# A change to a kernel

A Trainium2 kernel in Tile for eight cores. Each change is traced through the code before it is run; then its result is given, and at the end why.

## The inputs

From the reference program:

~~~python
kernel_name = 'mk_seq_postln_d1_jaxref_r8_92af12'
~~~

The reference program's inputs, by name, type and shape, before any split over the cores:

~~~text
L0_attn_x: bfloat16 [8, 1024, 128]
L0_attn_gamma: bfloat16 [128]
L0_attn_beta: bfloat16 [128]
L0_attn_f_in_w: bfloat16 [512, 128]
L0_attn_f_conv_w: bfloat16 [256, 1, 4]
L0_attn_f_conv_b: bfloat16 [256]
L0_attn_f_xproj_w: bfloat16 [40, 256]
L0_attn_f_dt_w: bfloat16 [256, 8]
L0_attn_f_dt_b: bfloat16 [256]
L0_attn_f_A_log: bfloat16 [256, 16]
L0_attn_f_D: bfloat16 [256]
L0_attn_f_out_w: bfloat16 [128, 256]
L0_attn_b_in_w: bfloat16 [512, 128]
L0_attn_b_conv_w: bfloat16 [256, 1, 4]
L0_attn_b_conv_b: bfloat16 [256]
L0_attn_b_xproj_w: bfloat16 [40, 256]
L0_attn_b_dt_w: bfloat16 [256, 8]
L0_attn_b_dt_b: bfloat16 [256]
L0_attn_b_A_log: bfloat16 [256, 16]
L0_attn_b_D: bfloat16 [256]
L0_attn_b_out_w: bfloat16 [128, 256]
L0_ffn_Wg: bfloat16 [128, 8]
L0_ffn_bg: bfloat16 [8]
L0_ffn_W0: bfloat16 [8, 128, 512]
L0_ffn_b0: bfloat16 [8, 512]
L0_ffn_W1: bfloat16 [8, 128, 512]
L0_ffn_b1: bfloat16 [8, 512]
L0_ffn_W2: bfloat16 [8, 512, 128]
L0_ffn_b2: bfloat16 [8, 128]
~~~

## The kernel

This version passes the check below.

~~~python
import concourse.bass as bass
import concourse.tile as tile
from concourse import mybir
F32 = mybir.dt.float32
BF = mybir.dt.bfloat16
HF = mybir.dt.float16
ACT = mybir.ActivationFunctionType
ALU = mybir.AluOpType
AX = mybir.AxisListType
EPS = 1e-5
T = 1024
K = 512
def input_shard_spec():
    return {"L0_attn_x": (("core_a", "core_b", "hbm"), None, None)}
def kernel(tc, ins, outs):
    nc = tc.nc
    out = outs[0]
    x = ins["L0_attn_x"]
    dirs = ("f", "b")
    def P_(d, name):
        return ins["L0_attn_%s_%s" % (d, name)]
    with (
        tc.sbuf_pool(name="const", bufs=1) as cp,
        tc.tile_pool(name="dram", bufs=1, space=bass.MemoryType.DRAM) as dp,
    ):
        ps_ctx = tc.psum_pool(name="ps", bufs=1)
        pp = ps_ctx.__enter__()
        mm_ctx = tc.psum_pool(name="psm", bufs=1)
        cur = [mm_ctx.__enter__(), dict(tag="mm", bufs=2)]
        def mmt(shape, dtype, name):
            return cur[0].tile(shape, dtype, name=name, **cur[1])
        psq_ctx = tc.psum_pool(name="psq", bufs=1)
        pq = psq_ctx.__enter__()
        X = [cp.tile([128, 4, 128], BF, name="X%d" % q) for q in range(2)]
        xv = x[0].rearrange("(q p c) d -> q p c d", p=128, c=4)
        inw, cw, xpw, dtw, alog, outw, vec, rows = {}, {}, {}, {}, {}, {}, {}, {}
        vlist = {"f": [("gamma", ins["L0_attn_gamma"][:].rearrange("(h p) -> h p", h=1), 1),
                       ("beta", ins["L0_attn_beta"][:].rearrange("(h p) -> h p", h=1), 1)],
                 "b": [("b0", ins["L0_ffn_b0"][:].rearrange("e (c p) -> (e c) p", p=128), 32),
                       ("b1", ins["L0_ffn_b1"][:].rearrange("e (c p) -> (e c) p", p=128), 32)]}
        for d in dirs:
            for nm in ("conv_b", "dt_b", "D"):
                vlist[d].append((d + nm, P_(d, nm)[:].rearrange("(h p) -> h p", h=2), 2))
            NV = sum(n for _, _, n in vlist[d])
            vec[d] = cp.tile([NV, 128], BF, name="vec" + d)
            r0 = 0
            for nm, ap, n in vlist[d]:
                rows[nm] = (d, r0)
                r0 += n
            inw[d] = cp.tile([128, 4, 128], BF, name="inw" + d)
            cw[d] = cp.tile([128, 2, 4], BF, name="cw" + d)
            xpw[d] = cp.tile([40, 256], BF, name="xpw" + d)
            dtw[d] = cp.tile([128, 2, 8], BF, name="dtw" + d)
            alog[d] = cp.tile([128, 2, 16], BF, name="alog" + d)
            outw[d] = cp.tile([128, 256], BF, name="outw" + d)
        Wg = cp.tile([128, 8], BF, name="Wg")
        bgB = cp.tile([128, 8], BF, name="bgB")
        b2 = cp.tile([8, 128], BF, name="b2")
        def ld(eng, what, d=None, part=0):
            if what == "X":
                eng.dma_start(out=X[d][:], in_=xv[d])
            elif what == "inw":
                eng.dma_start(out=inw[d][:], in_=P_(d, "in_w")[:, :].rearrange("(c p) k -> p c k", p=128))
            elif what == "cw":
                eng.dma_start(out=cw[d][:], in_=P_(d, "conv_w")[:, 0, :].rearrange("(h p) j -> p h j", p=128))
            elif what == "xpw":
                eng.dma_start(out=xpw[d][:], in_=P_(d, "xproj_w")[:, :])
            elif what == "dtw":
                eng.dma_start(out=dtw[d][:], in_=P_(d, "dt_w")[:, :].rearrange("(h p) r -> p h r", p=128))
            elif what == "alog":
                eng.dma_start(out=alog[d][:], in_=P_(d, "A_log")[:, :].rearrange("(h p) n -> p h n", p=128))
            elif what == "outw":
                eng.dma_start(out=outw[d][:], in_=P_(d, "out_w")[:, :])
            elif what == "vec":
                for nm, ap, n in (vlist[d][:2] if part == 0 else vlist[d][2:]):
                    r0 = rows[nm][1]
                    eng.dma_start(out=vec[d][r0:r0 + n, :], in_=ap)
        EN = mybir.EngineType
        ms = tc.manual_schedule(engines={EN.PE, EN.Activation, EN.DVE, EN.Pool})
        ms.__enter__()
        sp = tc.manual_schedule()
        sp.__enter__()
        epsb = cp.tile([128, 1], F32, name="epsb")
        nc.vector.memset(epsb[:], EPS)
        scr = cp.tile([128, 1], F32, name="scr")
        ld(nc.sync, "X", 0)
        ld(nc.scalar, "cw", "f")
        nc.scalar.activation(out=scr[:], in_=epsb[:], func=ACT.Sqrt)
        ld(nc.sync, "inw", "f")
        ld(nc.sync, "vec", "f", 0)
        ld(nc.sync, "vec", "f", 1)
        ld(nc.sync, "cw", "b")
        ld(nc.sync, "xpw", "f")
        ld(nc.sync, "dtw", "f")
        ld(nc.sync, "inw", "b")
        ld(nc.sync, "X", 1)
        ld(nc.sync, "alog", "f")
        ld(nc.sync, "alog", "b")
        ld(nc.sync, "outw", "f")
        ld(nc.sync, "vec", "b", 0)
        ld(nc.sync, "vec", "b", 1)
        ld(nc.sync, "xpw", "b")
        ld(nc.sync, "dtw", "b")
        ld(nc.sync, "outw", "b")
        nc.sync.dma_start(out=Wg[:], in_=ins["L0_ffn_Wg"][:, :])
        nc.sync.dma_start(out=bgB[:], in_=ins["L0_ffn_bg"][:].unsqueeze(0).to_broadcast([128, 8]))
        nc.sync.dma_start(out=b2[:], in_=ins["L0_ffn_b2"][:, :])
        Wg32 = cp.tile([128, 8], F32, name="Wg32")
        W0 = cp.tile([128, 8, 512], BF, name="W0")
        W1 = cp.tile([128, 8, 512], BF, name="W1")
        W2 = cp.tile([128, 8, 4, 128], BF, name="W2")
        ones = cp.tile([128, 128], BF, name="ones")
        nc.vector.memset(ones[:], 1.0)
        mhalf = cp.tile([128, 8], F32, name="mhalf")
        nc.vector.memset(mhalf[:], -0.5)
        ident = cp.tile([128, 128], BF, name="ident")
        nc.gpsimd.affine_select(out=ident[:], in_=ones[:], pattern=[[-1, 128]], compare_op=ALU.is_equal,
                                fill=0.0, base=0, channel_multiplier=1)
        warm = pq.tile([128, 512], F32, name="warm", tag="Q1")
        def heat(n):
            for _ in range(n):
                nc.tensor.matmul(warm[:, 0:128], lhsT=ones[:], rhs=ones[:], start=True, stop=True)
        heat(30)
        ident32 = cp.tile([128, 128], F32, name="ident32")
        identh = cp.tile([128, 128], HF, name="identh")
        nc.vector.tensor_copy(out=identh[:], in_=ident[:])
        nc.vector.tensor_copy(out=ident32[:], in_=ident[:])
        xhi = cp.tile([128, T + 6], HF, name="xhi")
        xlo = cp.tile([128, T + 6], HF, name="xlo")
        for t in (xhi, xlo):
            nc.gpsimd.memset(t[:, 0:3], 0.0)
            nc.gpsimd.memset(t[:, T + 3:T + 6], 0.0)
        r = cp.tile([128, 8, 128], F32, name="r")
        vecT, aneg, dgD, outwT, chi, clo, zwT, xpT, dtT, hst = {}, {}, {}, {}, {}, {}, {}, {}, {}, {}
        c_dram = {(d, q): dp.tile([16, K], HF, name="cd%s%d" % (d, q)) for d in dirs for q in range(2)}
        u32, sz, dt, duT, BT = {}, {}, {}, {}, {}
        def col(nm, i=0):
            d, r0 = rows[nm]
            return vecT[d][:, r0 + i:r0 + i + 1]
        scan_ctx = tc.sbuf_pool(name="scan", bufs=2)
        wp = scan_ctx.__enter__()
        psw, wts = {}, {}
        def w_vec(d, vps):
            n = vec[d].shape[0]
            nc.tensor.transpose(vps[:, 0:n], vec[d][:], ident[0:n, 0:n])
        def w_vev(d, vps):
            n = vec[d].shape[0]
            vecT[d] = cp.tile([128, n], F32, name="vecT" + d)
            nc.vector.tensor_copy(out=vecT[d][:], in_=vps[:, 0:n])
        def w_alloc(d):
            chi[d] = wp.tile([128, 2, 4, 128], HF, name="chi", bufs=2)
            clo[d] = wp.tile([128, 2, 4, 128], BF, name="clo", bufs=2)
            zwT[d] = wp.tile([128, 2, 128], BF, name="zwT", bufs=2)
            xpT[d] = wp.tile([128, 2, 96], F32, name="xpT", bufs=2)
            dtT[d] = wp.tile([8, 2, 128], HF, name="dtT", bufs=2)
            aneg[d] = cp.tile([128, 2, 16], F32, name="aneg" + d)
            dgD[d] = cp.tile([128, 2, 128], F32, name="dgD" + d)
            outwT[d] = cp.tile([128, 2, 128], HF, name="owT" + d)
            hst[d] = cp.tile([128, 16, 2], F32, name="hst" + d)
        dgs = {}
        def w_dg(d, h):
            dg = dgs[(d, h)] = wp.tile([128, 4, 128], BF, name="dg", tag="a", bufs=16)
            nc.gpsimd.affine_select(out=dg[:], in_=cw[d][:, h, :].unsqueeze(2).to_broadcast([128, 4, 128]), pattern=[[0, 4], [-1, 128]],
                                    compare_op=ALU.is_equal, fill=0.0, base=0, channel_multiplier=1)
        def w_psw(d, h, ps):
            psw[(d, h)] = ps
            nc.tensor.matmul(ps[:], lhsT=inw[d][:, h, :], rhs=dgs[(d, h)][:].rearrange("p a b -> p (a b)"), start=True, stop=True)
        def w_chi(d, h):
            nc.scalar.copy(out=chi[d][:, h, :, :].rearrange("p a b -> p (a b)"), in_=psw[(d, h)][:])
        def w_clo(d, h):
            nc.vector.tensor_tensor(out=clo[d][:, h, :, :].rearrange("p a b -> p (a b)"), in0=psw[(d, h)][:],
                                    in1=chi[d][:, h, :, :].rearrange("p a b -> p (a b)"), op=ALU.subtract)
        def w_tr(d, wt):
            wts[d] = wt
            for h in range(2):
                nc.tensor.transpose(wt[:, h * 128:(h + 1) * 128], inw[d][:, 2 + h, :], ident[:])
            for h in range(2):
                nc.tensor.transpose(wt[:, 512 + h * 40:552 + h * 40], xpw[d][:, h * 128:(h + 1) * 128], ident[0:40, 0:40])
            for h in range(2):
                nc.tensor.transpose(wt[0:8, 640 + h * 128:768 + h * 128], dtw[d][:, h, :], ident[:])
        def w_ev(d):
            wt = wts[d]
            tx = wt[:, 512:592].rearrange("p (h a) -> p h a", h=2)
            nc.scalar.copy(out=xpT[d][:, :, 0:8], in_=tx[:, :, 0:8])
            nc.scalar.copy(out=xpT[d][:, :, 32:96].rearrange("p h (a b) -> p h a b", a=2)[:, :, :, 0:16],
                           in_=tx[:, :, 8:40].rearrange("p h (a b) -> p h a b", a=2))
            nc.scalar.copy(out=dtT[d][:].rearrange("p h k -> p (h k)"), in_=wt[0:8, 640:896])
            nc.scalar.copy(out=zwT[d][:].rearrange("p h k -> p (h k)"), in_=wt[:, 0:256])
        def w_aneg(d):
            nc.scalar.activation(out=aneg[d][:], in_=alog[d][:], func=ACT.Exp)
            nc.scalar.activation(out=aneg[d][:], in_=aneg[d][:], func=ACT.Copy, scale=-1.0)
        def w_out(d, wo):
            for h in range(2):
                nc.tensor.transpose(wo[:, h * 128:(h + 1) * 128], outw[d][:, h * 128:(h + 1) * 128], ident[:])
        def w_oev(d, wo):
            nc.scalar.copy(out=outwT[d][:].rearrange("p h k -> p (h k)"), in_=wo)
        def w_misc(d):
            for h in range(2):
                nc.vector.tensor_scalar_mul(dgD[d][:, h, :], ident32[:], col(d + "D", h))
        lns, mv_, xh_, tp_ = {}, {}, {}, {}
        def ln_stat(q):
            st = wp.tile([128, 4, 6], F32, name="st", bufs=2)
            mv = mv_[q] = wp.tile([128, 4, 2], F32, name="mv", bufs=2)
            for c in range(4):
                nc.vector.bn_stats(out=st[:, c, :], in_=X[q][:, c, :])
            for c in range(4):
                nc.vector.bn_aggr(out=mv[:, c, :], in_=st[:, c, :])
            rstd = lns[q] = wp.tile([128, 4], F32, name="rstd", bufs=2)
            if q == 0:
                nc.scalar.activation(out=rstd[:], in_=mv[:, :, 1], func=ACT.Sqrt, bias=epsb[:])
            else:
                nc.vector.tensor_scalar_add(rstd[:], mv[:, :, 1], EPS)
                nc.gpsimd.tensor_tensor(out=rstd[:], in0=rstd[:], in1=mhalf[:, 0:4], op=ALU.pow)
        def ln_xh(q):
            xh = xh_[q] = wp.tile([128, 4, 128], F32, name="xh", bufs=1)
            for c in range(4):
                nc.vector.tensor_scalar(out=xh[:, c, :], in0=X[q][:, c, :], scalar1=mv_[q][:, c, 0:1], scalar2=lns[q][:, c:c + 1],
                                        op0=ALU.subtract, op1=ALU.mult)
        def ln_tp(q, tp):
            tp_[q] = tp
            for c in range(4):
                nc.tensor.transpose(tp[:, c, :], xh_[q][:, c, :], ident32[:])
        x32s = {}
        def ln_ev(q, part):
            sl = slice(3 + q * K, 3 + q * K + K)
            if part == 0:
                nc.scalar.activation(out=xhi[:, sl].rearrange("k (p c) -> k c p", c=4), in_=tp_[q][:], func=ACT.Identity,
                                     scale=col("gamma"), bias=col("beta"))
                return
            ln_xlo(q, ln_x32(q))
        def ln_x32(q):
            x32 = wp.tile([128, K], F32, name="x32", bufs=1)
            nc.vector.tensor_scalar(out=x32[:].rearrange("k (p c) -> k c p", c=4), in0=tp_[q][:],
                                    scalar1=col("gamma"), scalar2=col("beta"), op0=ALU.mult, op1=ALU.add)
            return x32
        def ln_xlo(q, x32):
            sl = slice(3 + q * K, 3 + q * K + K)
            nc.vector.tensor_sub(out=xlo[:, sl], in0=x32[:], in1=xhi[:, sl])
        def res2(q):
            nc.gpsimd.tensor_scalar_mul(r[:, q * 4:q * 4 + 4, :], X[q][:], 2.0)
        pend = []
        have = dict(c=0, b=0, d=0)
        def z_mm(d, q, h, ps):
            for k, xt in enumerate((xhi, xlo)):
                nc.tensor.matmul(ps[:], lhsT=zwT[d][:, h, :], rhs=xt[:, 3 + q * K:3 + q * K + K], start=(k == 0), stop=(k == 1))
        def zproj(d, q):
            sz[(d, q)] = wp.tile([128, 2, K], F32, name="sz", bufs=3)
            pz = [mmt([128, 512], F32, "psz") for _ in range(2)]
            for h in range(2):
                z_mm(d, q, h, pz[h])
            yield 2
            for h in range(2):
                nc.scalar.copy(out=sz[(d, q)][:, h, :], in_=pz[h][:])
            pend.append(sz[(d, q)])
        def prep_b():
            vps = mmt([128, 128], BF, "vps")
            w_vec("b", vps)
            wt = mmt([128, 896], BF, "wt")
            w_tr("b", wt)
            yield 2
            w_vev("b", vps)
            w_ev("b")
            yield 0
            wo = mmt([128, 2, 256], BF, "wo")
            for k, d in enumerate(dirs):
                w_out(d, wo[:, k, :])
            yield 1
            for k, d in enumerate(dirs):
                w_oev(d, wo[:, k, :])
            w_misc("b")
            w_aneg("b")
        def s_alloc(d, q):
            key = (d, q)
            u32[key] = wp.tile([128, 2, K], F32, name="u32", bufs=2)
            dt[key] = wp.tile([128, 2, K], F32, name="dt", bufs=2)
            duT[key] = wp.tile([128, 4, 256], HF, name="duT", bufs=2)
            BT[key] = wp.tile([128, 4, 16], F32, name="BT", bufs=3)
        def s_conv(d, q, h, ps, part):
            k = 0
            for wt, xt in ((chi, xhi), (clo, xhi), (chi, xlo)):
                for j in range(4):
                    o = 3 + q * K + (j - 3 if d == "f" else 3 - j)
                    if k in part:
                        nc.tensor.matmul(ps[:], lhsT=wt[d][:, h, j, :], rhs=xt[:, o:o + K], start=(k == 0), stop=(k == 11))
                    k += 1
        def s_u(d, q, h, ps):
            nc.scalar.activation(out=u32[(d, q)][:, h, :], in_=ps[:], func=ACT.Silu, bias=col(d + "conv_b", h))
        def s_psx(d, q, ps, hs=(0, 1)):
            for h in hs:
                nc.tensor.matmul(ps[:], lhsT=xpT[d][:, h, :], rhs=u32[(d, q)][:, h, :], start=(h == 0), stop=(h == 1))
        def s_xev(d, q, ps, bt=dict(tag="x32", bufs=1)):
            xr = wp.tile([8, K], HF, name="xr", tag="xh", bufs=1)
            bc = wp.tile([96, K], HF, name="bc", **bt)
            nc.scalar.copy(out=xr[:], in_=ps[0:8, :])
            nc.scalar.copy(out=bc[:], in_=ps[:])
            nc.sync.dma_start(out=c_dram[(d, q)][:], in_=bc[64:80, :])
            return xr, bc
        def s_dt(d, q, h, ps):
            nc.scalar.activation(out=dt[(d, q)][:, h, :], in_=ps[:], func=ACT.Softplus, bias=col(d + "dt_b", h))
        def s_pb(d, q, pb, bc):
            for c in range(4):
                nc.tensor.transpose(pb[:, c, :], bc[32:48, c * 128:(c + 1) * 128], identh[32:48, 32:48])
        def s_du(d, q, h, du):
            nc.vector.tensor_mul(out=du[:, h, :], in0=dt[(d, q)][:, h, :], in1=u32[(d, q)][:, h, :])
        def s_pt(h, du, pt):
            for c in range(4):
                nc.tensor.matmul(pt[:, c, :], lhsT=du[:, h, c * 128:(c + 1) * 128], rhs=identh[:], start=True, stop=True)
        def stage(d, q):
            key = (d, q)
            s_alloc(d, q)
            pu = []
            for h in range(2):
                ps = mmt([128, 512], F32, "psu")
                pu.append(ps)
                s_conv(d, q, h, ps, range(0, 6))
                yield 1 + h
                s_conv(d, q, h, ps, range(6, 12))
                yield 1 + h
            for h in range(2):
                s_u(d, q, h, pu[h])
            while pend:
                t = pend.pop()
                nc.scalar.activation(out=t[:], in_=t[:], func=ACT.Silu)
            yield 0
            ps = mmt([96, K], F32, "psx")
            for hs in ((0,), (1,)):
                s_psx(d, q, ps, hs)
                yield 1
            xr, bc = s_xev(d, q, ps)
            have["c"] += 1
            yield 0
            pd = []
            for h in range(2):
                ps2 = mmt([128, K], F32, "psd")
                pd.append(ps2)
                nc.tensor.matmul(ps2[:], lhsT=dtT[d][:, h, :], rhs=xr[:], start=True, stop=True)
            yield 2
            for h in range(2):
                s_dt(d, q, h, pd[h])
            yield 0
            pb = mmt([128, 4, 16], HF, "pb")
            s_pb(d, q, pb, bc)
            du = wp.tile([128, 2, K], HF, name="du", bufs=1)
            for h in range(2):
                s_du(d, q, h, du)
            nc.vector.tensor_copy(out=BT[key][:], in_=pb[:])
            have["b"] += 1
            yield 0
            pts = []
            for h in range(2):
                pt = mmt([128, 4, 128], F32, "pt")
                pts.append(pt)
                s_pt(h, du, pt)
            yield 2
            for h in range(2):
                nc.scalar.copy(out=duT[key][:, :, h * 128:(h + 1) * 128], in_=pts[h][:])
            have["d"] += 1
            yield 0
        def run(g):
            for _ in g:
                pass
        def norm(wp, src, dst, n, tag, late):
            st = wp.tile([128, n, 6], F32, name="st" + tag, bufs=1)
            mv = wp.tile([128, n, 2], F32, name="mv" + tag, bufs=1)
            for c in range(n):
                nc.vector.bn_stats(out=st[:, c, :], in_=src[:, c, :])
                if c % 2:
                    yield
            for c in range(n):
                nc.vector.bn_aggr(out=mv[:, c, :], in_=st[:, c, :])
            rs = wp.tile([128, n], F32, name="rs" + tag, bufs=1)
            nc.vector.tensor_scalar_add(rs[:], mv[:, :, 1], EPS)
            nc.gpsimd.tensor_tensor(out=rs[:], in0=rs[:], in1=mhalf[:, 0:n], op=ALU.pow)
            for _ in range(4 if late else 1):
                yield
            for c in range(n):
                nc.vector.tensor_scalar(out=dst[:, c, :], in0=src[:, c, :], scalar1=mv[:, c, 0:1], scalar2=rs[:, c:c + 1],
                                        op0=ALU.subtract, op1=ALU.mult)
                if c % 2:
                    yield
        xTs, wgts, accs = {}, {}, {}
        def gating(th, gp):
            def tg(t):
                return dict(bufs=1) if gp is cp else dict(tag=t, bufs=1 if t == "dg" else 2)
            c0 = th * 4
            x1 = gp.tile([128, 4, 128], F32, name="x1%d" % th, **tg("chi"))
            yield from norm(gp, r[:, c0:c0 + 4, :], x1, 4, "a%d" % th, th == 0)
            if th == 0:
                yield
            tp = mmt([128, 4, 128], F32, "tp1")
            for c in range(4):
                nc.tensor.transpose(tp[:, c, :], x1[:, c, :], ident32[:])
            yield
            if th == 0:
                yield
            xT = xTs[th] = gp.tile([128, 4, 128], HF, name="xT%d" % th, **tg("clo"))
            nc.scalar.copy(out=xT[:], in_=tp[:])
            if th == 0:
                yield
                yield
                xlT = gp.tile([128, 4, 128], HF, name="xlT", **tg("clo"))
                nc.vector.tensor_tensor(out=xlT[:], in0=tp[:], in1=xT[:], op=ALU.subtract)
                yield
                yield
                lg = mmt([128, 4, 8], F32, "lg")
                for c in range(4):
                    for k, xt in enumerate((xT, xlT)):
                        nc.tensor.matmul(lg[:, c, :], lhsT=xt[:, c, :], rhs=Wg[:], start=(k == 0), stop=(k == 1))
            else:
                xT32 = gp.tile([128, 4, 128], F32, name="xT32%d" % th, **tg("clo"))
                nc.scalar.copy(out=xT32[:], in_=tp[:])
                yield
                yield
                lg = mmt([128, 4, 8], F32, "lg")
                for c in range(4):
                    nc.tensor.matmul(lg[:, c, :], lhsT=xT32[:, c, :], rhs=Wg32[:], start=True, stop=True)
            yield
            if th == 0:
                yield
            ls = gp.tile([128, 4, 8], F32, name="ls%d" % th, bufs=1)
            nc.vector.tensor_tensor(out=ls[:], in0=lg[:], in1=bgB[:].unsqueeze(1).to_broadcast([128, 4, 8]), op=ALU.add)
            mx = gp.tile([128, 4, 8], F32, name="mx%d" % th, bufs=1)
            rep = gp.tile([128, 4, 8], F32, name="rep%d" % th, bufs=1)
            for c in range(4):
                nc.vector.max(out=mx[:, c, :], in_=ls[:, c, :])
            yield
            sm = gp.tile([128, 4, 1], F32, name="sm%d" % th, bufs=1)
            nc.vector.tensor_tensor(out=sm[:], in0=mx[:, :, 0:1], in1=mx[:, :, 1:2], op=ALU.add)
            nc.vector.memset(mx[:, :, 2:8], 3.0e38)
            e1 = gp.tile([128, 4, 8], F32, name="e1%d" % th, bufs=1)
            nc.vector.scalar_tensor_tensor(out=e1[:], in0=ls[:], scalar=2.0, in1=sm[:].to_broadcast([128, 4, 8]),
                                           op0=ALU.mult, op1=ALU.subtract)
            for c in range(4):
                nc.vector.match_replace(out=rep[:, c, :], in_to_replace=mx[:, c, :], in_values=ls[:, c, :], imm_value=-3.0e38)
            nc.vector.tensor_tensor(out=rep[:], in0=rep[:], in1=ls[:], op=ALU.not_equal)
            yield
            for _ in range(2 if th == 0 else 0):
                yield
            nc.scalar.activation(out=e1[:], in_=e1[:], func=ACT.Tanh, scale=0.5)
            yield
            if th == 0:
                yield
            nc.vector.scalar_tensor_tensor(out=e1[:], in0=e1[:], scalar=1.0, in1=rep[:], op0=ALU.add, op1=ALU.mult)
            wgt = wgts[th] = gp.tile([128, 4, 8], F32, name="wgt%d" % th, bufs=1)
            nc.vector.tensor_scalar_mul(wgt[:], e1[:], 0.5)
            wb = gp.tile([128, 4, 8], BF, name="wb%d" % th, bufs=1)
            nc.vector.tensor_copy(out=wb[:], in_=wgt[:])
            yield
            if th == 0:
                yield
            tw = mmt([8, 4, 128], BF, "tw")
            for c in range(4):
                nc.tensor.transpose(tw[:, c, :], wb[:, c, :], ident[:])
            yield
            if th == 0:
                yield
            wT = gp.tile([8, 4, 128], BF, name="wT%d" % th, **tg("dtT"))
            nc.scalar.copy(out=wT[:], in_=tw[:])
            yield
            if th == 0:
                yield
            pb = mmt([128, 4, 128], F32, "pb")
            for c in range(4):
                nc.tensor.matmul(pb[:, c, :], lhsT=wT[:, c, :], rhs=b2[:], start=True, stop=True)
            yield
            if th == 0:
                yield
            acc = accs[th] = gp.tile([128, 4, 128], F32, name="acc%d" % th, **tg("chi"))
            nc.vector.tensor_tensor(out=acc[:], in0=pb[:], in1=x1[:], op=ALU.add)
            yield
        w_alloc("f")
        w_alloc("b")
        for h in range(2):
            w_dg("f", h)
        nc.gpsimd.memset(xpT["f"][:], 0.0)
        for h in range(2):
            w_dg("b", h)
        nc.gpsimd.memset(xpT["b"][:], 0.0)
        res2(0)
        ln_stat(0)
        pswf = [pp.tile([128, 512], F32, name="psw", tag="y%d" % h) for h in range(2)]
        for h in range(2):
            w_psw("f", h, pswf[h])
        vps = pq.tile([128, 128], BF, name="vps", tag="Q0")
        w_vec("f", vps)
        w_chi("f", 0)
        nc.vector.reciprocal(out=lns[0][:], in_=lns[0][:])
        ln_xh(0)
        w_vev("f", vps)
        heat(6)
        ln_tp(0, mmt([128, 4, 128], F32, "tp"))
        w_tr("f", pq.tile([128, 896], BF, name="wt", tag="Q0"))
        w_clo("f", 0)
        ln_ev(0, 0)
        w_chi("f", 1)
        ln_ev(0, 1)
        w_clo("f", 1)
        pswb = pq.tile([128, 2, 512], F32, name="pswb", tag="Q1")
        for h in range(2):
            w_psw("b", h, pswb[:, h, :])
        key = ("f", 0)
        s_alloc("f", 0)
        pu = [mmt([128, 512], F32, "psu"), mmt([128, 512], F32, "psu")]
        for h in range(2):
            s_conv("f", 0, h, pu[h], range(12))
        w_ev("f")
        w_chi("b", 0)
        w_chi("b", 1)
        ln_stat(1)
        s_u("f", 0, 0, pu[0])
        w_clo("b", 0)
        w_clo("b", 1)
        res2(1)
        ln_xh(1)
        w_misc("f")
        s_u("f", 0, 1, pu[1])
        nc.scalar.activation(out=scr[:], in_=ident32[:, 0:1], func=ACT.Softplus)
        psx = mmt([96, K], F32, "psx")
        s_psx("f", 0, psx)
        tq = pq.tile([128, 4, 128], F32, name="tq", tag="Q0")
        ln_tp(1, tq)
        xr, bc = s_xev("f", 0, psx, dict(tag="a", bufs=16))
        pd = pq.tile([128, 2, K], F32, name="pd", tag="Q1")
        for _ in range(10):
            nc.tensor.matmul(pd[:, 0, 0:128], lhsT=ones[:], rhs=ones[:], start=True, stop=True)
        for h in range(2):
            nc.tensor.matmul(pd[:, h, :], lhsT=dtT["f"][:, h, :], rhs=xr[:], start=True, stop=True)
        x32 = ln_x32(1)
        ln_ev(1, 0)
        for h in range(2):
            s_dt("f", 0, h, pd[:, h, :])
        pb = mmt([128, 4, 16], HF, "pb")
        s_pb("f", 0, pb, bc)
        nc.vector.tensor_copy(out=BT[key][:], in_=pb[:])
        sz[key] = wp.tile([128, 2, K], F32, name="sz", bufs=3)
        pz = [pp.tile([128, K], F32, name="pz", tag="y%d" % h) for h in range(2)]
        for h in range(2):
            z_mm("f", 0, h, pz[h])
        w_aneg("f")
        du = wp.tile([128, 2, K], HF, name="du", bufs=1)
        pts = []
        for h in range(2):
            s_du("f", 0, h, du)
            pt = mmt([128, 4, 128], F32, "pt")
            pts.append(pt)
            s_pt(h, du, pt)
        wm2 = pq.tile([128, 512], F32, name="warm2", tag="Q1")
        for _ in range(8):
            nc.tensor.matmul(wm2[:, 0:128], lhsT=ones[:], rhs=ones[:], start=True, stop=True)
        for h in range(2):
            nc.vector.tensor_copy(out=duT[key][:, :, h * 128:(h + 1) * 128], in_=pts[h][:])
        ln_xlo(1, x32)
        def background():
            yield from stage("f", 1)
            yield from prep_b()
            yield from zproj("f", 1)
            yield from stage("b", 1)
            yield from zproj("b", 1)
            yield from zproj("b", 0)
            yield from stage("b", 0)
            nc.sync.dma_start(out=W1[:], in_=ins["L0_ffn_W1"][:, :, :].rearrange("e p h -> p e h"))
            nc.sync.dma_start(out=W0[:], in_=ins["L0_ffn_W0"][:, :, :].rearrange("e p h -> p e h"))
            yield
            nc.sync.dma_start(out=W2[:], in_=ins["L0_ffn_W2"][:, :, :].rearrange("e (c p) k -> p e c k", p=128))
            nc.scalar.copy(out=Wg32[:], in_=Wg[:])
            yield
            while 2 not in done:
                yield
            yield from gating(1, cp)
        phases = [("f", 0, True), ("f", 1, False), ("b", 1, True), ("b", 0, False)]
        pairs = [(ph, np_) for ph in range(4) for np_ in range(8)]
        state = {}
        yps = {}
        mt = {}
        cnt = [0]
        def diag(i):
            ph, np_ = pairs[i]
            key = phases[ph][0:2]
            n = np_ * 2
            Dg = wp.tile([128, 4, 128, 2], HF, name="Dg", bufs=3)
            if i < 2 or np_ in ((1, 2, 4, 5, 6, 7) if ph < 3 else (1, 3, 4, 5, 6, 7)):
                for j in range(2):
                    nc.gpsimd.affine_select(out=Dg[:, :, :, j], in_=BT[key][:, :, n + j:n + j + 1].to_broadcast([128, 4, 128]),
                                            pattern=[[0, 4], [-1, 128]], compare_op=ALU.is_equal, fill=0.0, base=0, channel_multiplier=1)
            else:
                for c in range(4):
                    for j in range(2):
                        nc.scalar.activation(out=Dg[:, c, :, j], in_=ident[:], func=ACT.Copy, scale=BT[key][:, c, n + j:n + j + 1])
            return Dg
        def qmm(i, h, Dg):
            key = phases[pairs[i][0]][0:2]
            Q = pq.tile([128, K, 2], F32, name="Q%d" % h, tag="Q%d" % h)
            for c in range(4):
                nc.tensor.matmul(Q[:, c * 128:(c + 1) * 128, :].rearrange("p t j -> p (t j)"), lhsT=duT[key][:, c, h * 128:(h + 1) * 128],
                                 rhs=Dg[:, c, :, :].rearrange("p t j -> p (t j)"), start=True, stop=True)
            return Q
        def ymm(i, j):
            ph, np_ = pairs[i]
            key = phases[ph][0:2]
            if np_ == 0 and j == 0:
                yps[ph] = [pp.tile([128, K], F32, name="y%d" % h, tag="y%d" % h) for h in range(2)]
            for h in range(2):
                nc.tensor.matmul(yps[ph][h][:], lhsT=identh[:], rhs=mt[(i, j)][:, h, :], start=(np_ == 0 and j == 0), stop=(np_ == 7 and j == 1))
            if np_ == (5 if ph < 3 else 1):
                nc.tensor.matmul(yps[ph][j][:], lhsT=dgD[key[0]][:, j, :], rhs=u32[key][:, j, :], start=False, stop=False)
        ygs = {}
        done = set()
        pos = {}
        def finish_y(ph):
            key = phases[ph][0:2]
            yg = ygs[ph] = wp.tile([128, 2, K], HF, name="yg", bufs=1)
            for h in range(2):
                nc.vector.tensor_tensor(out=yg[:, h, :], in0=yps[ph][h][:], in1=sz[key][:, h, :], op=ALU.mult)
        def finish_o(ph, cs=(0, 1, 2, 3)):
            d, q = phases[ph][0:2]
            if cs[0] == 0:
                pos[ph] = mmt([128, 4, 128], F32, "po")
            po = pos[ph]
            ygv = ygs[ph][:].rearrange("k h (p c) -> k h c p", c=4)
            for c in cs:
                for h in range(2):
                    nc.tensor.matmul(po[:, c, :], lhsT=ygv[:, h, c, :], rhs=outwT[d][:, h, :], start=(h == 0), stop=(h == 1))
        def finish_r(ph):
            d, q = phases[ph][0:2]
            done.add(ph)
            nc.vector.tensor_tensor(out=r[:, q * 4:q * 4 + 4, :], in0=pos[ph][:], in1=r[:, q * 4:q * 4 + 4, :], op=ALU.add)
        As = {}
        def exps(i, h):
            ph, np_ = pairs[i]
            d, q = key = phases[ph][0:2]
            for j in range(2):
                n = np_ * 2 + j
                a = As[(i, h, j)] = wp.tile([128, K], F32, name="a", bufs=16)
                nc.scalar.activation(out=a[:], in_=dt[key][:, h, :], func=ACT.Exp, scale=aneg[d][:, h, n:n + 1])
        Cbs = {}
        def cload(g):
            ph, np_ = pairs[g * 2]
            key = phases[ph][0:2]
            Cbs[g] = wp.tile([128, 4, K], HF, name="Cb", bufs=2)
            nc.sync.dma_start(out=Cbs[g][:], in_=c_dram[key][np_ * 2:np_ * 2 + 4, :].unsqueeze(0).to_broadcast([128, 4, K]))
        LAG = 2
        NP = len(pairs)
        gen = background()
        live = [0]
        fin = []
        def pump(n):
            for _ in range(n):
                live[0] = next(gen, 0) or 0
        def need(what, ph):
            while have[what] < ph:
                pump(1)
        halves = (slice(0, 256), slice(256, 512))
        chunks = [(th, e, c, slice(0, 512)) for th in (1, 0) for e in range(8 if th else 7) for c in range(4)]
        chunks += [(0, 7, c, hs) for hs in halves for c in range(4)]
        NPRE = 14
        PRE = {(NP - 4, 1): (0,), (NP - 3, 0): (1, 2), (NP - 3, 1): (3,), (NP - 2, 0): (4, 5), (NP - 2, 1): (6,), (NP - 1, 0): (7, 8), (NP - 1, 1): (9, 10),
               (NP, 0): (11, 12), (NP, 1): (13,)}
        pres = {}
        PUMPS = {(NP - 6, 1): 3, (NP - 5, 0): 2, (NP - 5, 1): 1, (NP - 4, 0): 3, (NP - 4, 1): 0, (NP - 3, 0): 1, (NP - 3, 1): 1, (NP - 2, 0): 0,
                 (NP - 2, 1): 0, (NP - 1, 0): 0, (NP - 1, 1): 0, (NP, 0): 0, (NP, 1): 0}
        ex = [2]
        def exps_upto(n):
            while ex[0] < min(n, 2 * NP):
                exps(ex[0] // 2, ex[0] % 2)
                ex[0] += 1
        def up(k, ps, w):
            th, e, c, sl = chunks[k]
            nc.tensor.matmul(ps[:, sl], lhsT=w[:, e, c * 128:(c + 1) * 128], rhs=xTs[th][:].rearrange("p c k -> p (c k)")[:, sl],
                             start=True, stop=True)
        def pre(k):
            e, c = k // 4, k % 4
            if k % 2 == 0:
                pres[k // 2] = wp.tile([128, 2, 2, 512], HF, name="pre", **(dict(tag="sz", bufs=3), dict(tag="sz", bufs=3), dict(tag="u32", bufs=2),
                                       dict(tag="dt", bufs=2), dict(tag="duT", bufs=2), dict(tag="du", bufs=1), dict(tag="pre", bufs=1))[k // 2])
            t = pres[k // 2]
            pg, ph = mmt([128, 512], F32, "pg"), mmt([128, 512], F32, "ph")
            up(k, pg, W1)
            up(k, ph, W0)
            nc.scalar.activation(out=t[:, k % 2, 0, :], in_=pg[:], func=ACT.Silu, bias=col("b1", e * 4 + c))
            nc.scalar.activation(out=t[:, k % 2, 1, :], in_=ph[:], func=ACT.Identity, bias=col("b0", e * 4 + c))
        G = {}
        hgs, pys = {}, {}
        NCH = 60
        def glu(k):
            th, e, c, sl = chunks[k]
            if (th, e) not in hgs:
                hgs[(th, e)] = wp.tile([128, 4, 512], HF, name="hg", tag="H", bufs=6)
            hg = hgs[(th, e)]
            if k < NPRE:
                t = pres[k // 2]
                (nc.gpsimd if 4 <= k < 8 else nc.vector).tensor_tensor(out=hg[:, c, :], in0=t[:, k % 2, 1, :], in1=t[:, k % 2, 0, :], op=ALU.mult)
                return
            sg = wp.tile([128, 512], HF, name="sg", tag="a", bufs=16)
            nc.scalar.activation(out=sg[:, sl], in_=G[k][0][:, sl], func=ACT.Silu, bias=col("b1", e * 4 + c))
            if c == 1 and 16 <= k < 64 or (c == 0 and (e == 3 and th or 44 <= k < 48 or k >= NCH)):
                hb = wp.tile([128, 512], HF, name="hb", tag="m", bufs=5)
                nc.scalar.activation(out=hb[:, sl], in_=G[k][1][:, sl], func=ACT.Identity, bias=col("b0", e * 4 + c))
                nc.gpsimd.tensor_tensor(out=hg[:, c, sl], in0=hb[:, sl], in1=sg[:, sl], op=ALU.mult)
            else:
                nc.vector.scalar_tensor_tensor(out=hg[:, c, sl], in0=G[k][1][:, sl], scalar=col("b0", e * 4 + c), in1=sg[:, sl],
                                               op0=ALU.add, op1=ALU.mult)
        cload(0)
        Dgs = {0: diag(0)}
        hq = []
        exps(0, 0)
        exps(0, 1)
        Dgs[1] = diag(1)
        def step(i):
            if i < NP and i % 2 == 0 and i // 2 + 1 < NP // 2:
                need("c", pairs[i + 2][0])
                cload(i // 2 + 1)
            if i < NP:
                need("d", pairs[i][0])
                ph, np_ = pairs[i]
                d, q, first = phases[ph]
                Hs = [wp.tile([128, 2, K], HF, name="H", bufs=6) for j in range(2)]
            for h in range(2):
                if (i, h) == (NP - 4, 1):
                    pump(2)
                if i < NP:
                    Q = qmm(i, h, Dgs[i])
                    for j in range(2):
                        n = np_ * 2 + j
                        a = As[(i, h, j)]
                        init = 0.0 if first else hst[d][:, n, h:h + 1]
                        H = Hs[j]
                        if d == "f":
                            nc.vector.tensor_tensor_scan(out=H[:, h, :], data0=a[:], data1=Q[:, :, j], initial=init, op0=ALU.mult, op1=ALU.add)
                        else:
                            nc.vector.tensor_tensor_scan(out=H[:, h, ::-1], data0=a[:, ::-1], data1=Q[:, ::-1, j], initial=init, op0=ALU.mult, op1=ALU.add)
                if LAG <= i < NP:
                    ymm(i - LAG, h)
                elif i == NP and h == 0:
                    for j in range(4):
                        ymm(NP - 2 + j // 2, j % 2)
                    glu(0)
                    glu(1)
                    finish_y(3)
                if i < NP - 7:
                    exps_upto(2 * i + 3 + h)
                else:
                    exps_upto(min(ex[0] + 2, 2 * i + 7 + h))
                held = False
                if fin and fin[0][0] == "r":
                    finish_o(fin[0][1], (2, 3))
                    finish_r(fin.pop(0)[1])
                if h == 0 and i in (LAG + 9, LAG + 17):
                    fin.append(("o", (i - LAG) // 8 - 1))
                if fin and live[0] < 2:
                    finish_o(fin[0][1], (0, 1))
                    fin[0] = ("r", fin[0][1])
                    held = True
                if h == 0 and i == LAG + 24:
                    finish_o(2)
                if h == 1 and i == LAG + 24:
                    finish_r(2)
                if h == 0:
                    for hd, n, H in hq:
                        e = K - 1 if hd == "f" else 0
                        nc.scalar.copy(out=hst[hd][:, n, :], in_=H[:, :, e])
                    hq.clear()
                if i == NP - 1:
                    for j in range(2):
                        if h == 0:
                            mt[(i, j)] = wp.tile([128, 2, K], HF, name="m", bufs=5)
                        (nc.vector if h == 1 else nc.gpsimd).tensor_tensor(
                            out=mt[(i, j)][:, h, :], in0=Hs[j][:, h, :], in1=Cbs[i // 2][:, (np_ * 2 + j) % 4, :], op=ALU.mult)
                if h == 1:
                    if i + 2 < NP:
                        need("b", pairs[i + 2][0])
                        Dgs[i + 2] = diag(i + 2)
                    if i < NP - 1:
                        for j in range(2):
                            n = np_ * 2 + j
                            H = Hs[j]
                            if first:
                                hq.append((d, n, H))
                            m = wp.tile([128, 2, K], HF, name="m", bufs=5)
                            eng = nc.vector if cnt[0] % 16 == 15 else nc.gpsimd
                            cnt[0] += 1
                            eng.tensor_tensor(out=m[:], in0=H[:], in1=Cbs[i // 2][:, n % 4, :].unsqueeze(1).to_broadcast([128, 2, K]), op=ALU.mult)
                            mt[(i, j)] = m
                    if i < NP and i >= LAG and pairs[i - LAG][1] == 7:
                        finish_y(pairs[i - LAG][0])
                if not held:
                    pump(PUMPS.get((i, h), 1))
                for k in PRE.get((i, h), ()):
                    pre(k)
                if (i, h) == (NP, 0):
                    finish_o(3)
        for i in range(NP + 1):
            step(i)
            if i == 0:
                for h in range(2):
                    nc.vector.tensor_copy(out=sz[key][:, h, :], in_=pz[h][:])
                pend.append(sz[key])
        sp.__exit__(None, None, None)
        every, mine = {}, {}
        for th in (1,):
            every[th] = wp.tile([128, 8, 4, 128], BF, name="every%d" % th, tag="Cb")
            mine[th] = wp.tile([128, 4, 128], BF, name="mine%d" % th, tag="dtT", bufs=2)
        ov = out[:, :, :].rearrange("r (q p c) d -> q p r c d", p=128, c=4)
        psq_ctx.__exit__(None, None, None)
        psg_ctx = tc.psum_pool(name="psg", bufs=1)
        pg_ = psg_ctx.__enter__()
        def updown(k):
            G[k] = [pg_.tile([128, 512], F32, name="pg", bufs=2),
                    mmt([128, 512], F32, "ph") if k % 3 == 2 else pg_.tile([128, 512], F32, name="ph", bufs=2)]
            up(k, G[k][0], W1)
            up(k, G[k][1], W0)
        def proj(k):
            th, e, t = chunks[k][0:3]
            if t == 0:
                pys[(th, e)] = pp.tile([128, 4, 128], F32, name="py", tag="y%d" % (e % 2))
            for c in range(4):
                nc.tensor.matmul(pys[(th, e)][:, t, :], lhsT=hgs[(th, e)][:, c, t * 128:(t + 1) * 128], rhs=W2[:, e, c, :],
                                 start=(c == 0), stop=(c == 3))
        def combine(k):
            th, e = chunks[k][0:2]
            ty = wp.tile([128, 4, 128], F32, name="ty", tag="Dg", bufs=3)
            nc.vector.tensor_tensor(out=ty[:], in0=pys[(th, e)][:], in1=wgts[th][:, :, e:e + 1].to_broadcast([128, 4, 128]), op=ALU.mult)
            adds.append((th, e, ty))
        adds = []
        def flush():
            while adds and adds[0][0] in accs:
                th, e, ty = adds.pop(0)
                if (th, e) == (0, 6):
                    for h in range(2):
                        hs = slice(2 * h, 2 * h + 2)
                        nc.gpsimd.tensor_tensor(out=accs[th][:, hs, :], in0=accs[th][:, hs, :], in1=ty[:, hs, :], op=ALU.add)
                    continue
                (nc.vector if e == 7 else nc.gpsimd).tensor_tensor(out=accs[th][:], in0=accs[th][:], in1=ty[:], op=ALU.add)
        def finish1():
            yield from norm(wp, accs[1][:], mine[1], 4, "b1", True)
            with tc.collective(replica_groups=[list(range(8))], shared_outs=[every[1][:]], sems=1) as cc:
                (recv,) = cc.sems
                cc.remote_dma_broadcast_einops(every[1][:], mine[1][:], remote_sem=recv, repeat="R p c k -> S p R c k")
                for _ in range(8):
                    yield
                cc.wait_inc(recv, 16, acquire=[every[1][:]])
            nc.sync.dma_start(out=ov[1], in_=every[1][:])
        updown(NPRE)
        updown(NPRE + 1)
        for j in range(2, 8):
            glu(j)
        finish_r(3)
        side = [gating(0, wp), gen]
        gdone = set(range(8))
        for _ in range(3):
            next(side[0])
        pj = cb = slot = ready = 0
        while NPRE + slot < NCH:
            k = NPRE + slot
            while ready < NCH and all(ready + j in gdone for j in range(4)):
                ready += 4
            for j in list(range(8 + slot * 2, min(10 + slot * 2, NPRE))) + [k]:
                if j < NCH:
                    glu(j)
                    gdone.add(j)
            if pj % 4 == 0 and cb < pj and chunks[cb][0] in wgts:
                combine(cb)
                cb += 4
            flush()
            updown(k + 2)
            for _ in range(2 if ready - pj > 4 else 1):
                if pj < ready and (pj % 4 or cb + 4 >= pj):
                    proj(pj)
                    pj += 1
                    if pj % 4 == 0:
                        break
            if k == 42:
                side.append(finish1())
            if True:
                for g in list(side):
                    if next(g, 0) == 0:
                        side.remove(g)
            slot += 1
        while side:
            if next(side[0], 0) == 0:
                side.pop(0)
        mhv = [wp.tile([128, 2, 128], BF, name="mine0%d" % h, tag="du", bufs=1) if h else wp.tile([128, 2, 128], BF, name="mine00", tag="dtT", bufs=2)
               for h in range(2)]
        evs = [wp.tile([128, 8, 2, 128], BF, name="ev%d" % h, tag=t, bufs=2) for h, t in enumerate(("dt", "duT"))]
        pyl = {}
        mvl, rsl = {}, {}
        def comb_stt(py, e, t, tt):
            nc.vector.scalar_tensor_tensor(out=accs[0][:, t, :], in0=py[:, tt, :], scalar=wgts[0][:, t, e:e + 1], in1=accs[0][:, t, :],
                                           op0=ALU.mult, op1=ALU.add)
        def last_proj(h):
            py = pyl[h] = pp.tile([128, 2, 128], F32, name="pyl", tag="y%d" % (1 - h))
            for tt in range(2):
                t = h * 2 + tt
                for c in range(4):
                    nc.tensor.matmul(py[:, tt, :], lhsT=hgs[(0, 7)][:, c, t * 128:(t + 1) * 128], rhs=W2[:, 7, c, :],
                                     start=(c == 0), stop=(c == 3))
        def last_stats(h):
            st = wp.tile([128, 2, 6], F32, name="stl%d" % h, bufs=1)
            mv = mvl[h] = wp.tile([128, 2, 2], F32, name="mvl%d" % h, bufs=1)
            for tt in range(2):
                nc.vector.bn_stats(out=st[:, tt, :], in_=accs[0][:, h * 2 + tt, :])
            for tt in range(2):
                nc.vector.bn_aggr(out=mv[:, tt, :], in_=st[:, tt, :])
            rs = rsl[h] = wp.tile([128, 2], F32, name="rsl%d" % h, bufs=1)
            nc.scalar.activation(out=rs[:], in_=mv[:, :, 1], func=ACT.Sqrt, bias=epsb[:])
        def last_norm(h):
            nc.vector.reciprocal(out=rsl[h][:], in_=rsl[h][:])
            for tt in range(2):
                nc.vector.tensor_scalar(out=mhv[h][:, tt, :], in0=accs[0][:, h * 2 + tt, :], scalar1=mvl[h][:, tt, 0:1], scalar2=rsl[h][:, tt:tt + 1],
                                        op0=ALU.subtract, op1=ALU.mult)
        for s in range(8):
            glu(NCH + s)
            if cb < pj and pj % 4 == 0 and cb < NCH:
                combine(cb)
                cb += 4
            flush()
            if NCH + s + 2 < len(chunks):
                updown(NCH + s + 2)
            if pj < NCH:
                proj(pj)
                pj += 1
            if s == 5:
                last_proj(0)
        assert cb == pj == NCH
        nc.scalar.activation(out=scr[:], in_=epsb[:], func=ACT.Sqrt)
        for tt in range(2):
            comb_stt(pyl[0], 7, tt, tt)
        last_proj(1)
        last_stats(0)
        for tt in range(2):
            comb_stt(pyl[1], 7, 2 + tt, tt)
        last_norm(0)
        with tc.collective(replica_groups=[list(range(8))], shared_outs=[evs[0][:], evs[1][:]], sems=2) as cc:
            sems = cc.sems
            cc.remote_dma_broadcast_einops(evs[0][:], mhv[0][:], remote_sem=sems[0], repeat="R p c k -> S p R c k")
            last_stats(1)
            last_norm(1)
            cc.remote_dma_broadcast_einops(evs[1][:], mhv[1][:], remote_sem=sems[1], repeat="R p c k -> S p R c k")
            for h in range(2):
                cc.wait_inc(sems[h], 16, acquire=[evs[h][:]])
                (nc.sync, nc.scalar)[h].dma_start(out=ov[0][:, :, 2 * h:2 * h + 2, :], in_=evs[h][:])
        ms.__exit__(None, None, None)
        psg_ctx.__exit__(None, None, None)
        mm_ctx.__exit__(None, None, None)
        scan_ctx.__exit__(None, None, None)
        ps_ctx.__exit__(None, None, None)
~~~

## The check

Each version is built for the chip and then run in the instruction-level simulator with its race detector on. The run must end, and the outputs must be finite and agree with the reference within bounds. A version can fail by a data race, a semaphore race, a deadlock, NaN or inf, wrong values, a read of memory that it has not written, or a refusal by the build. The simulator fills memory that was never written with NaN and refuses most reads of bytes that still belong to an earlier tile. Tile gives a tile its slot at its first write; tiles of one tag take their slots in the order in which the code first writes them, while other ready work may be reordered; a deadlock over slots is found when the kernel is built.

## Change 1, to the kernel above

~~~diff
--- before.py
+++ after.py
@@ -577,7 +577,7 @@
             ph, np_ = pairs[i]
             key = phases[ph][0:2]
             n = np_ * 2
-            Dg = wp.tile([128, 4, 128, 2], HF, name="Dg", bufs=3)
+            Dg = wp.tile([128, 4, 128, 2], HF, name="Dg", bufs=4)
             if i < 2 or np_ in ((1, 2, 4, 5, 6, 7) if ph < 3 else (1, 3, 4, 5, 6, 7)):
                 for j in range(2):
                     nc.gpsimd.affine_select(out=Dg[:, :, :, j], in_=BT[key][:, :, n + j:n + j + 1].to_broadcast([128, 4, 128]),
@@ -817,7 +817,7 @@
                                  start=(c == 0), stop=(c == 3))
         def combine(k):
             th, e = chunks[k][0:2]
-            ty = wp.tile([128, 4, 128], F32, name="ty", tag="Dg", bufs=3)
+            ty = wp.tile([128, 4, 128], F32, name="ty", tag="Dg", bufs=4)
             nc.vector.tensor_tensor(out=ty[:], in0=pys[(th, e)][:], in1=wgts[th][:, :, e:e + 1].to_broadcast([128, 4, 128]), op=ALU.mult)
             adds.append((th, e, ty))
         adds = []
@@ -841,11 +841,11 @@
             nc.sync.dma_start(out=ov[1], in_=every[1][:])
         updown(NPRE)
         updown(NPRE + 1)
-        for j in range(2, 8):
+        for j in range(2, 11):
             glu(j)
         finish_r(3)
         side = [gating(0, wp), gen]
-        gdone = set(range(8))
+        gdone = set(range(11))
         for _ in range(3):
             next(side[0])
         pj = cb = slot = ready = 0
@@ -853,7 +853,7 @@
             k = NPRE + slot
             while ready < NCH and all(ready + j in gdone for j in range(4)):
                 ready += 4
-            for j in list(range(8 + slot * 2, min(10 + slot * 2, NPRE))) + [k]:
+            for j in list(range(11 + slot * 2, min(13 + slot * 2, NPRE))) + [k]:
                 if j < NCH:
                     glu(j)
                     gdone.add(j)
~~~

### Trace

1. Hunk by hunk.
- `diag`: tag `Dg` goes from 3 to 4 slots of [128,4,128,2] HF.
- `combine`: `ty`, same tag `Dg`, also 4 slots, [128,4,128] F32.
- Prologue: `glu(8)`, `glu(9)`, `glu(10)` move ahead of `finish_r(3)`; `gdone` starts as 0..10. Touches `pres[4]`, `pres[5]`, `hgs[(1,2)]` in tag `H`.
- Loop: the list of early chunks starts at 11 instead of 8.

2. Coverage of the glu calls. `for j in range(2, 11)` emits 2..10; 0 and 1 come from `step(NP)`. Slot 0 has range(11,13), so 11, 12, then k=14. Slot 1 has range(13,14), so 13, then 15. Slot 2 has range(15,14), empty, so only 16. Each of 0..13 is emitted once. Closed.

3. Are the operands of 8..10 written? `pre(k)` fills chunks 7..10 in step NP-1 and 11..13 in step NP, all before the prologue. `if k < NPRE` sends 8..10 to `nc.vector`, HF in SBUF for both inputs and output, legal. `hg` for (1,2) is the third `hg`, in six slots of tag `H`, whose older H tiles have readers already emitted. `finish_r(3)` now queues behind three more DVE multiplies, none of which needs its result. No cycle.

4. Does proj read an unwritten `hg`? `ready` rises only when four consecutive chunks are in `gdone`. At slot 0 chunk 11 is absent, so `ready` is 8; at slot 1, 11 is in, so `ready` is 12, one trip sooner than before. Projection of 8..11 follows glu of 8..11. In a middle trip, slot 20, k=34, the list is only [34]. The last trip is slot 45, k=59. `assert cb == pj == NCH` is approached from an equal or earlier `ready`, so nothing is slowed.

5. Slots of `Dg`. Diag tiles are 1024 × 2 = 2048 B and `ty` is 512 × 4 = 2048 B. A fourth slot only loosens waiting. The question is room: +2048 B per partition.

6. Is there room? Sum per partition, with tiles rounded to 32 B as Tile pads them. Const pool:
- X 2048, vec 512, inw 2048, cw 64, xpw 1024, dtw 64, alog 128, outw 1024: 6912.
- Wg, bgB, b2 320; epsb, scr 64; Wg32 32: 7328.
- W0, W1, W2 24576: 31904.
- ones, mhalf, ident, ident32, identh 1312: 33216.
- xhi, xlo 2 × 2080: 37376. r 4096: 41472.
- vecT 32 + 288; aneg 256, dgD 2048, owT 1024, hst 256: 45376.
- `gating(1, cp)`: x1 2048, norm 160, xT 1024, xT32 2048, ls/mx/rep 384, sm 32, e1/wgt 256, wb 64, wT 1024, acc 2048 = 9088. Const total 54464.

7. Pool `scan`, tags at their largest tile:
- chi 4096, clo 4096, zwT 1024, xpT 1536, dtT 2 × 1024 (`wT0`, `mine1`): 12800.
- a 16 × 2048: 45568. st, mv, rstd 320: 45888. xh, x32 4096: 49984.
- sz 12288, u32 8192, dt 8192: 78656.
- duT 2 × 4096 (the `pre` tile is larger): 86848. BT 768: 87616.
- du 4096 and pre 4096: 95808.
- Dg, old 3 × 2048: 101952. yg 2048: 104000.
- Cb: `every1` is 8·4·128 BF = 8192, two slots by pool default: 120384.
- H 6 × 4096 (`hg`): 144960. m 5 × 2048: 155200.
- `gating(0, wp)` own tags 896, finish1 norm 160, stl/mvl/rsl 256: 156512.

8. Old total: 54464 + 156512 = 210976. The Trainium skill's SBUF page gives 224 KiB active less 16 KiB of DMA-descriptor scratch, about 208 KiB or 212992 B. The old kernel has 2016 B left. New total: 210976 + 2048 = 213024, which is 32 B over. Both pools are open together until the end, so nothing is reused between them. The margin is thin and rests on the 32 B rounding: without rounding the new sum would fit, while any further builder reservation would only enlarge the excess.

9. Weighing. The reordering of glu is sound by steps 2 to 4, and `ty` loses no ordering. The only fault found is the fourth `Dg` slot exceeding the partition by one 32 B unit, met when slots are given addresses, before anything runs. The forecast is a refusal by the build for lack of SBUF space, with doubt left by the 32 B margin.

Verdict before the run: the build refuses it (chance of passing: 24 in 100).

### Result

The version was refused by the build.

~~~text
ValueError: Not enough space for pool "scan" with 154.84375 kb per partition, max_allocated=0 in MemoryType.SB. There was 154.65625 kb per partition left
Pool allocated at kernel.py:161
~~~

## Trying a fix

Steps 6 to 8 found this fault: the fourth `Dg` slot of 2048 B. Pool `scan` asks for 154.84375 kb, 158560 B, exactly step 7's 156512 + 2048. The pool had 154.65625 kb, 158368 B, left, so 192 B must go, against step 8's 32.

~~~diff
--- before.py
+++ after.py
@@ -895,11 +895,11 @@
                                      start=(c == 0), stop=(c == 3))
         def last_stats(h):
-            st = wp.tile([128, 2, 6], F32, name="stl%d" % h, bufs=1)
-            mv = mvl[h] = wp.tile([128, 2, 2], F32, name="mvl%d" % h, bufs=1)
+            st = wp.tile([128, 2, 6], F32, name="stl%d" % h, tag="st", bufs=2)
+            mv = mvl[h] = wp.tile([128, 2, 2], F32, name="mvl%d" % h, tag="mv", bufs=2)
             for tt in range(2):
                 nc.vector.bn_stats(out=st[:, tt, :], in_=accs[0][:, h * 2 + tt, :])
             for tt in range(2):
                 nc.vector.bn_aggr(out=mv[:, tt, :], in_=st[:, tt, :])
-            rs = rsl[h] = wp.tile([128, 2], F32, name="rsl%d" % h, bufs=1)
+            rs = rsl[h] = wp.tile([128, 2], F32, name="rsl%d" % h, tag="rstd", bufs=2)
             nc.scalar.activation(out=rs[:], in_=mv[:, :, 1], func=ACT.Sqrt, bias=epsb[:])
         def last_norm(h):
~~~

The tail statistics held 64 + 32 + 32 B for each of two halves, 256 B in all. They now reuse the two slots each of `st`, `mv` and `rstd`, whose last readers run in `ln_xh(1)` or before. `scan` falls to 158304 B, 64 B under the limit, with both `Dg` slots counts and the moved `glu` calls kept. Each half has its own slot, so no wait cycle arises. The remaining risk is a fault in the reordered `glu` calls that the refusal hid. Chance of passing: 90 in 100.

The patched version passed the check.

The pass confirms that 256 B fewer in `scan` are enough and that the moved `glu` calls hold in the check; the patched version was not run on a chip. The patch cures the fault and keeps the whole change. It gives up the separate tail statistics slots, whose first writes now follow the last uses of the `ln_stat` tiles. The tiles of `norm` in `finish1`, 160 B, are another place to save, but alone they fall 32 B short of the 192 B needed.

## Why change 1 failed

A pool must fit in what the pools still open before it have left. The rule comes from the message. `const` is entered before `scan` and leaves after it, so the two cannot share space. Before the change, three `Dg` slots left 1856 B free, less than one more slot of 2048 B.

On a chip. The build refuses this version, so no program exists and nothing reaches a chip.

The trace in hindsight. The forecast was right, by the real cause. Steps 6 to 8 decided it; step 7's sum for `scan` holds.

Step 8 is false in these numbers: "The old kernel has 2016 B left" should be 1856 B, "New total: 210976 + 2048 = 213024, which is 32 B over" should be 192 B over, because the room for `scan` is 158368 B rather than 158528 B. Its "without rounding the new sum would fit" was tested by no run. Step 9 repeats the slip: "one 32 B unit" is six such units.

The printed `const` tiles and the room left add up to 212832 B, 160 B under the 212992 B that step 8 takes from the skill page's approximate 208 KiB. The message does not say what takes those 160 B.

The patched version keeps the `glu` move and the fourth slot, which bears out steps 2 to 4 for that run.

To carry over. When a change raises `bufs` on a tag in a nearly full kernel, add up every tag of the pools open together in bytes, at the largest tile and with padding, and treat a remainder within a few hundred bytes of the approximate limit as unproven.
